# Pacing of the Pool queue's look-ahead row gathers against earlier gathers in the edge-gated GNN kernel

A Trainium2 kernel in raw Bass, reviewed for correctness before it was run.

## The reference

~~~python
import numpy as np
import jax
import jax.numpy as jnp
def _softmax(x, axis=-1):
    return jax.nn.softmax(x, axis=axis)
def _gelu(x):
    return jax.nn.gelu(x, approximate=True)
def _silu(x):
    return jax.nn.silu(x)
def _sigmoid(x):
    return jax.nn.sigmoid(x)
def _layernorm(x, axis=-1, eps=1e-05):
    m = jnp.mean(x, axis=axis, keepdims=True)
    v = jnp.var(x, axis=axis, keepdims=True)
    return (x - m) / jnp.sqrt(v + eps)
def _scatter_add(tgt, idx, src, axis=0):
    return tgt.at[idx].add(src)
def _segment_sum(src, seg, n):
    return jax.ops.segment_sum(src, seg, n)
kernel_name = 'mk_gnn_preln_d1_gnn_r8_15a96f'
def setup_inputs(seed: int=0):
    np.random.seed(seed)
    _w = jnp.asarray
    def _rec_inputs():
        import jax
        import jax.numpy as jnp
        _gk = jax.random.key(seed)
        x = -0.0005121 + 1.001 * jax.random.normal(jax.random.fold_in(_gk, 1), (12500, 64), jnp.float32)
        _s = jax.random.randint(jax.random.fold_in(_gk, 2), (200000,), 0, 12500, jnp.int32)
        _d = jax.random.randint(jax.random.fold_in(_gk, 3), (200000,), 0, 12500, jnp.int32)
        _loop = jnp.arange(12500, dtype=jnp.int32)
        src = jnp.concatenate([_s, _d, _loop])
        dst = jnp.concatenate([_d, _s, _loop])
        _o = jnp.argsort(dst, stable=True)
        src = src[_o]
        dst = dst[_o]
        edge_attr_32 = -5.3897e-05 + 0.999841 * jax.random.normal(jax.random.fold_in(_gk, 11), (412500, 32), jnp.float32)
        return (x, src, dst, edge_attr_32)
    x, src, dst, edge_attr_32 = _rec_inputs()
    def _L0_gnn_setup():
        import jax, jax.numpy as jnp
        import numpy as np
        N = 6250
        E = 100000
        IN_DIM = 64
        OUT_DIM = 64
        PE_DIM = 32
        HID = 64
        gelu = lambda t: jax.nn.gelu(t, approximate=False)
        key = jax.random.key(seed)
        ks = jax.random.split(key, 12)
        def lin(k, fan_in, fan_out):
            bound = 1.0 / np.sqrt(fan_in)
            kw, kb = jax.random.split(k)
            W = jax.random.uniform(kw, (fan_in, fan_out), jnp.float32, -bound, bound)
            b = jax.random.uniform(kb, (fan_out,), jnp.float32, -bound, bound)
            return (W, b)
        x = jax.random.normal(ks[0], (N, IN_DIM), jnp.float32)
        pe_val = jax.random.normal(ks[1], (E, PE_DIM), jnp.float32)
        pe_index = jax.random.randint(ks[2], (2, E), 0, N, jnp.int64 if jax.config.jax_enable_x64 else jnp.int32)
        W0, b0 = lin(ks[3], PE_DIM, HID)
        W1, b1 = lin(ks[4], HID, HID)
        W2, b2 = lin(ks[5], HID, HID)
        W3, b3 = lin(ks[6], HID, IN_DIM)
        Wo, bo = lin(ks[7], IN_DIM, OUT_DIM)
        return {'x': x, 'pe_val': pe_val, 'pe_index': pe_index, 'W0': W0, 'b0': b0, 'W1': W1, 'b1': b1, 'W2': W2, 'b2': b2, 'W3': W3, 'b3': b3, 'Wo': Wo, 'bo': bo}
    _L0_gnn_all = _L0_gnn_setup()
    _L0_gnn_in = {k: v for k, v in _L0_gnn_all.items() if k in ('W0', 'b0', 'W1', 'b1', 'W2', 'b2', 'W3', 'b3', 'Wo', 'bo')}
    del _L0_gnn_all
    return {'x': x, 'src': src, 'dst': dst, 'edge_attr_32': edge_attr_32, 'L0_gnn_W0': _L0_gnn_in['W0'], 'L0_gnn_b0': _L0_gnn_in['b0'], 'L0_gnn_W1': _L0_gnn_in['W1'], 'L0_gnn_b1': _L0_gnn_in['b1'], 'L0_gnn_W2': _L0_gnn_in['W2'], 'L0_gnn_b2': _L0_gnn_in['b2'], 'L0_gnn_W3': _L0_gnn_in['W3'], 'L0_gnn_b3': _L0_gnn_in['b3'], 'L0_gnn_Wo': _L0_gnn_in['Wo'], 'L0_gnn_bo': _L0_gnn_in['bo']}
def reference(x, src, dst, edge_attr_32, L0_gnn_W0, L0_gnn_b0, L0_gnn_W1, L0_gnn_b1, L0_gnn_W2, L0_gnn_b2, L0_gnn_W3, L0_gnn_b3, L0_gnn_Wo, L0_gnn_bo):
    import jax
    import jax.numpy as jnp
    def _L0_gnn_ref(x, pe_val, pe_index, W0, b0, W1, b1, W2, b2, W3, b3, Wo, bo):
        import jax, jax.numpy as jnp
        import numpy as np
        N = 6250
        E = 100000
        IN_DIM = 64
        OUT_DIM = 64
        PE_DIM = 32
        HID = 64
        gelu = lambda t: jax.nn.gelu(t, approximate=False)
        h0 = pe_val @ W0 + b0
        h = gelu(h0) @ W1 + b1
        h = gelu(h) @ W2 + b2
        h0 = h0 + h
        score = h0 @ W3 + b3
        src, dst = (pe_index[0], pe_index[1])
        msg = x[src] * score
        n = x.shape[0]
        sums = jax.ops.segment_sum(msg, dst, num_segments=n)
        cnt = jax.ops.segment_sum(jnp.ones((msg.shape[0], 1), msg.dtype), dst, num_segments=n)
        wV = sums / jnp.maximum(cnt, 1.0)
        return wV @ Wo + bo
    edge_index = jnp.stack([src, dst])
    h = jnp.maximum(_layernorm(x, axis=-1), 0.0)
    x = x + _L0_gnn_ref(h, edge_attr_32, edge_index, L0_gnn_W0, L0_gnn_b0, L0_gnn_W1, L0_gnn_b1, L0_gnn_W2, L0_gnn_b2, L0_gnn_W3, L0_gnn_b3, L0_gnn_Wo, L0_gnn_bo)
    return x
_drawn_inputs = setup_inputs
def setup_inputs(seed=0):
    import zlib
    import numpy as np
    out = dict(_drawn_inputs(seed))
    spreads = {}
    factors = {'L0_gnn_b0': 4.477,
     'L0_gnn_W1': 8.0,
     'L0_gnn_b1': 8.0,
     'L0_gnn_W2': 8.0,
     'L0_gnn_b2': 4.844,
     'L0_gnn_b3': 3.051}
    for name, (base, spread) in spreads.items():
        noise = np.random.default_rng([zlib.crc32(name.encode()), seed]).standard_normal(out[name].shape)
        drawn = base * np.exp(spread * noise) if base else spread * noise
        out[name] = jnp.asarray(drawn.astype(out[name].dtype))
    for name, factor in factors.items():
        out[name] = (out[name] * factor).astype(out[name].dtype)
    return out
~~~

## The kernel before

This version passed the check below.

~~~python
from contextlib import ExitStack
import concourse.bass as bass
from concourse import mybir
F32 = mybir.dt.float32
I32 = mybir.dt.int32
ALU = mybir.AluOpType
ACT = mybir.ActivationFunctionType
AX_X = mybir.AxisListType.X
P = 128
N = 12500
D = 64
DE = 32
E = 412500
TILES = 8
HALF = TILES // 2 * P
BLOCK = TILES * P
NB = -(-E // BLOCK)
LAST_TILES = TILES - (NB * BLOCK - E) // P
assert LAST_TILES >= TILES - 1
WIN = 64
DC = D + 1
NP = 125
NC = N // NP
LATE_TILES = 4
N_EARLY = N - LATE_TILES * NP
EP = N_EARLY // NC
EARLY_BLOCKS = -(-NB * (N_EARLY + NP) // N)
EPS = 1e-5
G_RING = 16
IDX_GROUP = 8
IDX_GROUPS = 4
IN_RING = 4
RAW = 6
LN_ROWS = 25
CHUNKS = -(-NB // P)
C_W1 = 0
C_W0 = C_W1 + P
C_FOLD = C_W0 + P
C_W3 = C_FOLD + D + DE + 1
C_B0 = C_W3 + D
C_B1 = C_B0 + 1
C_WO = C_B1 + 1
C_E = C_WO + DC
C_B3 = C_E + D + DE + 1
C_BO = C_B3 + D
C_ALL = C_BO + D
def edge_gated_layer(nc, x, edges, src, dst, dst_rows, weights, out):
    with ExitStack() as ctx:
        def sb(name, shape, dt=F32):
            return ctx.enter_context(nc.sbuf_tensor(name, shape, dt))
        def psum(name):
            return ctx.enter_context(nc.psum_tensor(name, [P, 512], F32))
        def sem(name):
            return ctx.enter_context(nc.semaphore(name))
        h_dram = nc.dram_tensor("h_rows", [N, D], F32, kind="Internal").ap()
        bounds_dram = nc.dram_tensor("block_bounds", [2, CHUNKS * P], I32, kind="Internal").ap()
        wp = sb("wp", [P, C_ALL])
        w_last = sb("w_last", [D + DE + 1, D])
        w1 = wp[:, C_W1:C_W1 + P]
        w0 = wp[0:2 * DE, C_W0:C_W0 + P]
        b0 = wp[:, C_B0:C_B0 + 1]
        wo = wp[0:DC, C_WO:C_WO + DC]
        bo = wp[0:NP, C_BO:C_BO + D]
        xs = sb("xs", [NP, NC, D])
        x_late = sb("x_late", [NP, LATE_TILES, D])
        y_late = sb("y_late", [NP, LATE_TILES, D])
        acc = sb("acc", [DC, N + WIN])
        ln_d = sb("ln_d", [P, 4, LN_ROWS, D])
        ln_sq = sb("ln_sq", [P, 2, LN_ROWS, D])
        ln_sum = sb("ln_sum", [P, 4, LN_ROWS])
        ln_var = sb("ln_var", [P, 4, LN_ROWS])
        ln_std = sb("ln_std", [P, 4, LN_ROWS])
        dst_i = sb("dst_i", [P, NB, TILES], I32)
        dst_rel = dst_i[:, :, :].bitcast(F32)
        rows_i = sb("rows_i", [P, 2, BLOCK], I32)
        bounds = sb("bounds", [P, 2, CHUNKS], I32)
        base_b = sb("base_b", [P, NB], I32)
        top = rows_i[0:1, 0, 0:NB]
        span = sb("span", [1, NB], I32)
        late = sb("late", [1, 1], I32)
        widest = sb("widest", [1, 1], I32)
        iota_i = sb("iota_i", [P, WIN], I32)
        iota = sb("iota", [P, WIN])
        idx = sb("idx", [P, IDX_GROUPS, IDX_GROUP, TILES], I32)
        pair = sb("pair", [2 * DE, IN_RING, HALF])
        act_in = sb("act_in", [D + DE + 1, IN_RING, 2, HALF])
        g1 = sb("g1", [P, 2, HALF])
        rows = sb("rows", [P, G_RING, TILES, D])
        hot = ln_sq[:, :, 0:TILES, :]
        msg = sb("msg", [P, 2, TILES, DC])
        fill = sb("fill", [P, 2])
        shifted = sb("shifted", [P, TILES])
        ps_h0 = [psum("ps_h0a"), psum("ps_h0b")]
        ps_h1 = [psum("ps_h1a"), psum("ps_h1b")]
        ps_s = [psum("ps_sa"), psum("ps_sb")]
        ps_w = [psum("ps_wa"), psum("ps_wb")]
        x_in = [sem(f"x_in{c}") for c in range(4)]
        x_late_in = sem("x_late_in")
        weights_in = sem("weights_in")
        rows_in = [sem(f"rows_in{c}") for c in range(2)]
        bounds_out = sem("bounds_out")
        base_in = sem("base_in")
        dst_in = sem("dst_in")
        h_out = sem("h_out")
        y_out = sem("y_out")
        set_up = sem("set_up")
        fill_ready = sem("fill_ready")
        ones_ready = sem("ones_ready")
        acc_zero = sem("acc_zero")
        ln_step = sem("ln_step")
        ln_centred = sem("ln_centred")
        ln_squared = sem("ln_squared")
        ln_var_ready = sem("ln_var_ready")
        ln_std_ready = sem("ln_std_ready")
        h_ready = sem("h_ready")
        raw_ready = sem("raw_ready")
        fold_done = sem("fold_done")
        w_last_ready = sem("w_last_ready")
        bounds_step = sem("bounds_step")
        bounds_ready = sem("bounds_ready")
        plan_ready = sem("plan_ready")
        pair_in = [sem(f"pair_in{s}") for s in range(IN_RING)]
        attr_in = [sem(f"attr_in{s}") for s in range(IN_RING)]
        idx_in = [sem(f"idx_in{q}") for q in range(IDX_GROUPS)]
        gathered = [sem(f"gathered{s}") for s in range(G_RING)]
        h0_done = sem("h0_done")
        g1_done = sem("g1_done")
        h1_done = sem("h1_done")
        g2_done = sem("g2_done")
        score_done = sem("score_done")
        gathers_begun = sem("gathers_begun")
        first_hot = sem("first_hot")
        added = sem("added")
        msg_done = sem("msg_done")
        sums_done = sem("sums_done")
        acc_done = sem("acc_done")
        win_hot = sem("win_hot")
        win_shift = sem("win_shift")
        windows_ended = sem("windows_ended")
        win_sums = sem("win_sums")
        x_biased = sem("x_biased")
        proj_done = sem("proj_done")
        cnt_ready = sem("cnt_ready")
        y_mul = sem("y_mul")
        y_ready = sem("y_ready")
        x_nodes = x.rearrange("(p c) d -> p c d", p=NP)
        h_nodes = h_dram.rearrange("(p c) d -> p c d", p=NP)
        y_nodes = out[0:N_EARLY, :].rearrange("(p c) d -> p c d", p=EP)
        LN_STEPS = NC // LN_ROWS
        jobs = [(LN_ROWS, NP)] * LN_STEPS + [(2 * TILES, P)] * (RAW // 2)
        ln_y = ln_d[0:EP, :, :, :].rearrange("p k n d -> p (k n) d")
        PER = 512 // DC
        groups = [(c, min(PER, NC - c)) for c in range(0, NC, PER)]
        def blocks_loop(eng, first, end, unroll, step):
            turns = (end - first) // unroll
            if turns < 2:
                turns = 0
            else:
                with eng.Fori(0, turns) as i:
                    for u in range(unroll):
                        step(i * unroll + (first + u), first + u)
            for b in range(first + turns * unroll, end):
                step(b, b)
        def uses(b, ring):
            return (b >> ring.bit_length() - 1) + 1
        def tiles_of(b):
            return LAST_TILES if isinstance(b, int) and b == NB - 1 else TILES
        block = ctx.enter_context(nc.Block())
        @block.sync
        def _(sp):
            def load_idx(group, part, n=IDX_GROUP):
                sp.dma_start(idx[:, part, 0:n, :],
                             src[bass.ds(group * IDX_GROUP, n), :, :].rearrange("b p t -> p b t")
                             ).then_inc(idx_in[part], 16)
            def load_pair(b, s):
                sp.dma_start(pair[:, s % IN_RING, :],
                             edges[one(b), :, :, :].rearrange("o g f j -> (o g f) j")
                             ).then_inc(pair_in[s % IN_RING], 16)
            def load_attr(b, s):
                sp.dma_start(act_in[D:D + DE, s % IN_RING, :, :],
                             edges[one(b), :, :, :].rearrange("o g f j -> f (o g) j")
                             ).then_inc(attr_in[s % IN_RING], 16)
            load_idx(0, 0)
            for c in range(LN_STEPS):
                cols = slice(c * LN_ROWS, (c + 1) * LN_ROWS)
                sp.dma_start(xs[:, cols, :], x_nodes[:, cols, :]).then_inc(x_in[c], 16)
            for part in range(1, IDX_GROUPS):
                load_idx(part, part)
            sp.dma_start(wp[:, :], weights).then_inc(weights_in, 16)
            for b in range(2):
                load_pair(b, b)
                load_attr(b, b)
            sp.dma_start(dst_i[:, :, :], dst).then_inc(dst_in, 16)
            for c in range(CHUNKS):
                n = len(range(c, NB, CHUNKS))
                if c >= 2:
                    sp.wait_ge(bounds_step, 1 + 2 * (c - 1))
                sp.dma_start(rows_i[0:n, c % 2, :], dst_rows[c:NB:CHUNKS, :]
                             ).then_inc(rows_in[c % 2], 16)
            for b in range(2, IN_RING):
                load_pair(b, b)
                load_attr(b, b)
            sp.dma_start(x_late[:, :, :], x[N_EARLY:N, :].rearrange("(t p) d -> p t d", p=NP)
                         ).then_inc(x_late_in, 16)
            sp.wait_ge(bounds_step, 1 + 2 * CHUNKS)
            sp.dma_start(bounds_dram.rearrange("m (p c) -> p m c", p=P), bounds[:, :, :]
                         ).then_inc(bounds_out, 16)
            sp.wait_ge(bounds_out, 16)
            sp.dma_start(base_b[:, :], bounds_dram[0:1, 0:NB].broadcast_to([P, NB])
                         ).then_inc(base_in, 16)
            sp.dma_start(top[:, :], bounds_dram[1:2, 0:NB]).then_inc(base_in, 16)
            def ahead(b, s):
                sp.wait_ge(h0_done, b + 1)
                load_pair(b + IN_RING, s + IN_RING)
                sp.wait_ge(score_done, b + 1)
                load_attr(b + IN_RING, s + IN_RING)
            GROUPS = -(-NB // IDX_GROUP)
            TURNS = GROUPS // IDX_GROUPS - 1
            def group_ahead(group, part, n=IDX_GROUP):
                for u in range(IDX_GROUP):
                    ahead(group * IDX_GROUP + u, u)
                sp.wait_ge(msg_done, group * IDX_GROUP + IDX_GROUP)
                load_idx(group + IDX_GROUPS, part, n)
            with sp.Fori(0, TURNS) as i:
                for part in range(IDX_GROUPS):
                    group_ahead(i * IDX_GROUPS + part, part)
            for group in range(TURNS * IDX_GROUPS, GROUPS - IDX_GROUPS):
                group_ahead(group, group % IDX_GROUPS,
                            min(IDX_GROUP, NB - (group + IDX_GROUPS) * IDX_GROUP))
            for b in range((GROUPS - IDX_GROUPS) * IDX_GROUP, NB - IN_RING):
                ahead(b, b)
            for half in range(2):
                k0, k1 = half * len(groups) // 2, (half + 1) * len(groups) // 2
                c0, c1 = groups[k0][0], sum(groups[k1 - 1])
                sp.wait_ge(y_ready, k1)
                sp.dma_start(y_nodes[:, c0:c1, :], ln_y[:, c0:c1, :]).then_inc(y_out, 16)
            sp.wait_ge(y_ready, len(groups) + 1)
            sp.dma_start(out[N_EARLY:N, :].rearrange("(t p) d -> p t d", p=NP), y_late[:, :, :]
                         ).then_inc(y_out, 16)
            sp.wait_ge(y_out, 16 * 3)
            sp.wait_ge(h_out, 16 * LN_STEPS)
        @block.gpsimd
        def _(pool):
            pool.iota(iota_i[:, :], pattern=[[1, WIN]], base=0, channel_multiplier=0
                      ).then_inc(set_up, 1)
            def gather(b, s, table):
                slot, part, at = s % G_RING, s // IDX_GROUP % IDX_GROUPS, s % IDX_GROUP
                if at == 0:
                    pool.wait_ge(idx_in[part], uses(b, IDX_GROUP * IDX_GROUPS) * 16)
                pool.sem_inc(gathers_begun, 1)
                for t in range(tiles_of(b)):
                    pool.indirect_dma_start(
                        rows[:, slot, t, :], None, table,
                        bass.IndirectOffsetOnAxis(ap=idx[:, part, at, t:t + 1], axis=0),
                    ).then_inc(gathered[slot], 16)
            for b in range(RAW):
                gather(b, b, x)
            pool.wait_ge(h_out, 16 * LN_STEPS)
            for b in range(RAW, G_RING):
                gather(b, b, h_dram)
            def gather_ahead(b, s):
                pool.wait_ge(msg_done, b + 1)
                pool.wait_ge(gathered[(s + G_RING - 1) % G_RING],
                             uses(b + G_RING - 1, G_RING) * 16 * TILES)
                gather(b + G_RING, s + G_RING, h_dram)
            blocks_loop(pool, 0, NB - G_RING, IDX_GROUP * IDX_GROUPS, gather_ahead)
        @block.scalar
        def _(act):
            def ln_act(k, n, parts):
                act.wait_ge(ln_centred, k + 1)
                if k >= 2:
                    act.wait_ge(ln_var_ready, k - 1)
                act.activation(ln_sq[0:parts, k % 2, 0:n, :], ln_d[0:parts, k % 4, 0:n, :],
                               ACT.Square).then_inc(ln_squared, 1)
            def ln_root(k, n, parts):
                act.wait_ge(ln_var_ready, k + 1)
                act.activation(ln_std[0:parts, k % 4, 0:n], ln_var[0:parts, k % 4, 0:n],
                               ACT.Sqrt).then_inc(ln_std_ready, 1)
            def store_h(k):
                act.wait_ge(h_ready, k + 1)
                cols = slice(k * LN_ROWS, (k + 1) * LN_ROWS)
                act.dma_start(h_nodes[:, cols, :], ln_d[0:NP, k % 4, :, :]).then_inc(h_out, 16)
            def gelus(b, s):
                act.wait_ge(h0_done, b + 1)
                act.activation(g1[:, s % 2, :], ps_h0[s % 2][:, :], ACT.Gelu, bias=b0
                               ).then_inc(g1_done, 1)
                act.wait_ge(h1_done, b + 1)
                for g in range(2):
                    act.activation(act_in[0:D, s % IN_RING, g, :],
                                   ps_h1[s % 2][g * D:(g + 1) * D, :], ACT.Gelu,
                                   bias=wp[g * D:(g + 1) * D, C_B1:C_B1 + 1]
                                   ).then_inc(g2_done, 1)
            act.wait_ge(fill_ready, 1)
            act.activation(act_in[D + DE:D + DE + 1, :, :, :].rearrange("p s g j -> p (s g j)"),
                           fill[D + DE:D + DE + 1, 1:2].to_broadcast([1, IN_RING * 2 * HALF]),
                           ACT.Copy).then_inc(ones_ready, 1)
            for k in range(LN_STEPS + 1):
                if k < LN_STEPS:
                    ln_act(k, *jobs[k])
                if k >= 1:
                    ln_root(k - 1, *jobs[k - 1])
                if k >= 2:
                    store_h(k - 2)
            store_h(LN_STEPS - 1)
            act.wait_ge(weights_in, 16)
            gelus(0, 0)
            act.activation(acc[:, :], fill[0:DC, 0:1].to_broadcast([DC, N + WIN]), ACT.Copy
                           ).then_inc(acc_zero, 1)
            for k in range(LN_STEPS, len(jobs) + 1):
                if k < len(jobs):
                    ln_act(k, *jobs[k])
                if k > LN_STEPS:
                    ln_root(k - 1, *jobs[k - 1])
            blocks_loop(act, 1, NB, IN_RING, gelus)
        @block.tensor
        def _(pe):
            pe.wait_ge(weights_in, 16)
            pe.matmul(ps_s[0][0:D + DE + 1, 0:D], wp[:, C_FOLD:C_FOLD + D + DE + 1],
                      wp[:, C_W3:C_W3 + D], start=True, stop=False)
            pe.matmul(ps_s[0][0:D + DE + 1, 0:D], wp[0:1, C_E:C_E + D + DE + 1],
                      wp[0:1, C_B3:C_B3 + D], start=False, stop=True).then_inc(fold_done, 1)
            def first(b, s):
                pe.wait_ge(pair_in[s % IN_RING], uses(b, IN_RING) * 16)
                pe.matmul(ps_h0[s % 2][:, :], w0, pair[:, s % IN_RING, :], start=True, stop=True
                          ).then_inc(h0_done, 1)
            def second(b, s):
                pe.wait_ge(g1_done, b + 1)
                pe.matmul(ps_h1[s % 2][:, :], w1, g1[:, s % 2, :], start=True, stop=True
                          ).then_inc(h1_done, 1)
            def last(b, s):
                pe.wait_ge(attr_in[s % IN_RING], uses(b, IN_RING) * 16)
                pe.wait_ge(g2_done, (b + 1) * 2)
                for t in range(TILES):
                    g, j = t % 2, t // 2
                    mm = pe.matmul(ps_s[s % 2][:, t * D:(t + 1) * D],
                                   act_in[:, s % IN_RING, g, j * P:(j + 1) * P],
                                   w_last[:, :], start=(t == 0), stop=(t == TILES - 1),
                                   skip_group_check=True)
                mm.then_inc(score_done, 1)
            def sums(b, s, window, onehot):
                n = tiles_of(b)
                for t in range(n):
                    last = pe.matmul(window, msg[:, s % 2, t, :], onehot[:, t, :],
                                     start=(t == 0), stop=(t == n - 1))
                return last
            def narrow(b, s):
                pe.wait_ge(msg_done, b + 1)
                if s == 0:
                    pe.wait_ge(first_hot, 1)
                sums(b, s, ps_w[s % 2][0:DC, 0:WIN], hot[:, s % 2, :, :]).then_inc(sums_done, 1)
            def wide(b, s):
                pe.wait_ge(msg_done, b + 1)
                spanned = pe.value_load(span[0:1, one(b)], min_val=0, max_val=N)
                with pe.Fori(0, (spanned >> WIN.bit_length() - 1) + 1) as w:
                    pe.wait_ge(win_hot, w + 1)
                    sums(b, s, ps_w[0][0:DC, 0:WIN], hot[:, 0, :, :]).then_inc(win_sums, 1)
            def project_early():
                pe.wait_ge(acc_done, 1)
                for k, (c, n) in enumerate(groups):
                    if k >= 2:
                        pe.wait_ge(y_mul, k - 1)
                    for j in range(n):
                        mm = pe.matmul(ps_h1[k % 2][0:EP, j * DC:(j + 1) * DC],
                                       acc[:, c + j:c + j + (EP - 1) * NC + 1:NC], wo,
                                       start=(j == 0), stop=(j == n - 1), skip_group_check=True)
                    mm.then_inc(proj_done, 1)
                pe.wait_ge(y_mul, len(groups))
            def project_late():
                pe.wait_ge(acc_done, 2)
                for t in range(LATE_TILES):
                    at = N_EARLY + t * NP
                    mm = pe.matmul(ps_h1[0][0:NP, t * DC:(t + 1) * DC], acc[:, at:at + NP], wo,
                                   start=(t == 0), stop=(t == LATE_TILES - 1), skip_group_check=True)
                mm.then_inc(proj_done, 1)
            def steps(first_block, end, summed):
                def step(b, s):
                    second(b, s)
                    first(b + 1, s + 1)
                    summed(b - 1, s - 1)
                    last(b, s)
                blocks_loop(pe, first_block, end, IN_RING, step)
            def finish(summed):
                second(NB - 1, NB - 1)
                summed(NB - 2, NB - 2)
                last(NB - 1, NB - 1)
                summed(NB - 1, NB - 1)
            first(0, 0)
            second(0, 0)
            first(1, 1)
            pe.wait_ge(w_last_ready, 1)
            pe.wait_ge(ones_ready, 1)
            last(0, 0)
            second(1, 1)
            first(2, 2)
            last(1, 1)
            pe.wait_ge(plan_ready, 1)
            flag = pe.value_load(widest[0:1, 0:1], min_val=0, max_val=N)
            with pe.If(flag < WIN):
                narrow(0, 0)
                steps(2, EARLY_BLOCKS + 1, narrow)
                project_early()
                steps(EARLY_BLOCKS + 1, NB - 1, narrow)
                finish(narrow)
            with pe.Else():
                wide(0, 0)
                steps(2, NB - 1, wide)
                finish(wide)
                project_early()
            project_late()
        @block.vector
        def _(dve):
            own = [0]
            def chained(ins):
                own[0] += 1
                ins.then_inc(ln_step, 1)
                dve.wait_ge(ln_step, own[0])
            dve.memset(fill[:, 0:1], 0.0)
            dve.memset(fill[:, 1:2], 1.0).then_inc(fill_ready, 1)
            dve.memset(msg[:, :, :, D:DC], 1.0)
            dve.memset(bounds[:, :, :], 0).then_inc(bounds_step, 1)
            dve.wait_ge(set_up, 1)
            dve.tensor_copy(iota[:, :], iota_i[:, :]).then_inc(set_up, 1)
            def source(k):
                if k < LN_STEPS:
                    return xs[:, k * LN_ROWS:(k + 1) * LN_ROWS, :]
                n = jobs[k][0]
                flat = rows[:, 0:RAW, :, :].rearrange("p b t d -> p (b t) d")
                return flat[:, (k - LN_STEPS) * n:(k - LN_STEPS + 1) * n, :]
            def centre(k):
                n, parts = jobs[k]
                d, s = ln_d[0:parts, k % 4, 0:n, :], ln_sum[0:parts, k % 4, 0:n]
                if k < LN_STEPS:
                    dve.wait_ge(x_in[k], 16)
                else:
                    per = RAW // (len(jobs) - LN_STEPS)
                    for b in range((k - LN_STEPS) * per, (k - LN_STEPS + 1) * per):
                        dve.wait_ge(gathered[b], 16 * TILES)
                    dve.wait_ge(h_out, 16 * LN_STEPS)
                chained(dve.tensor_reduce(s, source(k), AX_X, ALU.add))
                chained(dve.tensor_scalar(s, s, 1.0 / D, None, ALU.mult))
                dve.tensor_tensor(d, source(k), s.unsqueeze(2).to_broadcast([parts, n, D]),
                                  ALU.subtract).then_inc(ln_centred, 1)
            def variance(k):
                n, parts = jobs[k]
                v = ln_var[0:parts, k % 4, 0:n]
                dve.wait_ge(ln_squared, k + 1)
                chained(dve.tensor_reduce(v, ln_sq[0:parts, k % 2, 0:n, :], AX_X, ALU.add))
                dve.tensor_scalar(v, v, 1.0 / D, EPS, ALU.mult, ALU.add).then_inc(ln_var_ready, 1)
            def finish(k):
                n, parts = jobs[k]
                d, r = ln_d[0:parts, k % 4, 0:n, :], ln_std[0:parts, k % 4, 0:n]
                dve.wait_ge(ln_std_ready, k + 1)
                dve.wait_ge(ln_centred, k + 1)
                chained(dve.reciprocal(r, r))
                to = d if k < LN_STEPS else source(k)
                dve.scalar_tensor_tensor(out=to, in0=d, scalar=0.0,
                                         in1=r.unsqueeze(2).to_broadcast([parts, n, D]),
                                         op0=ALU.max, op1=ALU.mult
                                         ).then_inc(h_ready if k < LN_STEPS else raw_ready, 1)
            iota_tiles = iota[:, :].unsqueeze(1).to_broadcast([P, TILES, WIN])
            def one_hot(to, rel):
                return dve.tensor_tensor(to, rel.unsqueeze(2).to_broadcast([P, TILES, WIN]),
                                         iota_tiles, ALU.is_equal)
            def message(b, s):
                dve.wait_ge(score_done, b + 1)
                n = tiles_of(b)
                dve.wait_ge(gathered[s % G_RING], (uses(b, G_RING) - 1) * 16 * TILES + 16 * n)
                dve.tensor_tensor(msg[:, s % 2, 0:n, 0:D],
                                  ps_s[s % 2][:, 0:n * D].rearrange("p (t d) -> p t d", d=D),
                                  rows[:, s % G_RING, 0:n, :], ALU.mult).then_inc(msg_done, 1)
            def rel_of(b):
                return dst_rel[:, one(b), :].rearrange("p o t -> p (o t)")
            centre(0)
            for k in range(LN_STEPS):
                if k + 1 < LN_STEPS:
                    centre(k + 1)
                variance(k)
                finish(k)
            for c in range(CHUNKS):
                n = len(range(c, NB, CHUNKS))
                dve.wait_ge(rows_in[c % 2], 16 * (c // 2 + 1))
                if c == 0:
                    dve.wait_ge(bounds_step, 1)
                dve.tensor_reduce(bounds[0:n, 0, c:c + 1], rows_i[0:n, c % 2, :], AX_X, ALU.min
                                  ).then_inc(bounds_step, 1)
                dve.tensor_reduce(bounds[0:n, 1, c:c + 1], rows_i[0:n, c % 2, :], AX_X, ALU.max
                                  ).then_inc(bounds_step, 1)
            dve.wait_ge(fold_done, 1)
            dve.tensor_copy(w_last[:, :], ps_s[0][0:D + DE + 1, 0:D]).then_inc(w_last_ready, 1)
            centre(LN_STEPS)
            for k in range(LN_STEPS, len(jobs)):
                if k + 1 < len(jobs):
                    centre(k + 1)
                variance(k)
                finish(k)
                if k == LN_STEPS:
                    dve.wait_ge(raw_ready, 1)
                    message(0, 0)
            dve.wait_ge(base_in, 32)
            chained(dve.tensor_tensor(span[:, :], top[:, :], base_b[0:1, :], ALU.subtract))
            chained(dve.tensor_reduce(widest[:, :], span[:, :], AX_X, ALU.max))
            chained(dve.tensor_reduce(late[:, :], base_b[0:1, EARLY_BLOCKS:NB], AX_X, ALU.min))
            chained(dve.tensor_scalar(late[:, :], late[:, :], -1.0, float(N_EARLY + WIN - 1),
                                      ALU.mult, ALU.add))
            dve.tensor_tensor(widest[:, :], widest[:, :], late[:, :], ALU.max
                              ).then_inc(plan_ready, 1)
            dve.wait_ge(dst_in, 16)
            chained(dve.tensor_tensor(dst_rel, dst_i[:, :, :],
                                      base_b[:, :].unsqueeze(2).to_broadcast([P, NB, TILES]),
                                      ALU.subtract))
            dve.wait_ge(acc_zero, 1)
            dve.wait_ge(set_up, 2)
            dve.wait_ge(raw_ready, len(jobs) - LN_STEPS)
            dve.wait_ge(plan_ready, 1)
            def bias_residual():
                dve.tensor_tensor(xs[0:EP, :, :], xs[0:EP, :, :],
                                  bo[0:EP].unsqueeze(1).to_broadcast([EP, NC, D]), ALU.add
                                  ).then_inc(x_biased, 1)
                dve.wait_ge(x_late_in, 16)
                dve.tensor_tensor(x_late[:, :, :], x_late[:, :, :],
                                  bo.unsqueeze(1).to_broadcast([NP, LATE_TILES, D]), ALU.add
                                  ).then_inc(x_biased, 1)
            def output(k, got, n, parts, y, residual):
                dve.wait_ge(proj_done, k + 1)
                got = got[0:parts, 0:n * DC].rearrange("p (j d) -> p j d", d=DC)
                cnt = ln_sum[0:parts, k % 4, 0:n]
                dve.tensor_scalar(cnt.unsqueeze(2), got[:, :, D:DC], 1.0, None, ALU.max
                                  ).then_inc(cnt_ready, 1)
                dve.wait_ge(cnt_ready, 2 * k + 1)
                dve.reciprocal(cnt, cnt).then_inc(cnt_ready, 1)
                dve.wait_ge(cnt_ready, 2 * k + 2)
                dve.tensor_tensor(y, got[:, :, 0:D], cnt.unsqueeze(2).to_broadcast([parts, n, D]),
                                  ALU.mult).then_inc(y_mul, 1)
                dve.wait_ge(y_mul, k + 1)
                dve.tensor_tensor(y, y, residual, ALU.add).then_inc(y_ready, 1)
            def output_early():
                dve.sem_inc(acc_done, 1)
                dve.wait_ge(x_biased, 2)
                for k, (c, n) in enumerate(groups):
                    output(k, ps_h1[k % 2], n, EP, ln_y[:, c:c + n, :], xs[0:EP, c:c + n, :])
            def output_late():
                dve.sem_inc(acc_done, 1)
                output(len(groups), ps_h1[0], LATE_TILES, NP, y_late[:, :, :], x_late[:, :, :])
            def add_window(b, s):
                base = dve.value_load(base_b[0:1, one(b)], min_val=0, max_val=N - 1)
                dve.wait_ge(sums_done, b + 1)
                if s > 0:
                    dve.wait_ge(added, b)
                place = acc[:, bass.ds(base, WIN)]
                dve.tensor_tensor(place, place, ps_w[s % 2][0:DC, 0:WIN], ALU.add
                                  ).then_inc(added, 1)
            def narrow(b, s):
                one_hot(hot[:, s % 2, :, :], rel_of(b))
                message(b, s)
            def program_narrow():
                one_hot(hot[:, 0, :, :], rel_of(0)).then_inc(first_hot, 1)
                narrow(1, 1)
                add_window(0, 0)
                bias_residual()
                def step(b, s):
                    narrow(b, s)
                    add_window(b - 1, s - 1)
                blocks_loop(dve, 2, EARLY_BLOCKS + 1, G_RING, step)
                dve.wait_ge(added, EARLY_BLOCKS)
                output_early()
                blocks_loop(dve, EARLY_BLOCKS + 1, NB, G_RING, step)
                add_window(NB - 1, NB - 1)
                dve.wait_ge(added, NB)
            def wide(b, s):
                if s > 0:
                    message(b, s)
                base = dve.value_load(base_b[0:1, one(b)], min_val=0, max_val=N - 1)
                spanned = dve.value_load(span[0:1, one(b)], min_val=0, max_val=N)
                dve.tensor_copy(shifted[:, :], rel_of(b)).then_inc(win_shift, 1)
                with dve.Fori(0, (spanned >> WIN.bit_length() - 1) + 1) as w:
                    dve.wait_ge(win_shift, w * 2 + 1)
                    one_hot(hot[:, 0, :, :], shifted[:, :]).then_inc(win_hot, 1)
                    dve.wait_ge(win_hot, w + 1)
                    dve.tensor_scalar(shifted[:, :], shifted[:, :], float(-WIN), None, ALU.add
                                      ).then_inc(win_shift, 1)
                    dve.wait_ge(win_sums, w + 1)
                    at = nc.s_assert_within(
                        base + w * WIN, min_val=0, max_val=N,
                        skip_runtime_bounds_check_because="w * WIN is at most the block's span")
                    place = acc[:, bass.ds(at, WIN)]
                    dve.tensor_tensor(place, place, ps_w[0][0:DC, 0:WIN], ALU.add
                                      ).then_inc(win_shift, 1)
                dve.wait_ge(win_shift, ((spanned >> WIN.bit_length() - 1) + 1) * 2 + 1)
                dve.sem_inc(windows_ended, 1)
                dve.sem_clear(win_shift)
                dve.sem_clear(win_hot)
                dve.sem_clear(win_sums)
            flag = dve.value_load(widest[0:1, 0:1], min_val=0, max_val=N)
            with dve.If(flag < WIN):
                program_narrow()
            with dve.Else():
                bias_residual()
                wide(0, 0)
                blocks_loop(dve, 1, NB, G_RING, wide)
                output_early()
            output_late()
def one(b):
    return bass.ds(b, 1)
def kernel(x, src, dst, edge_attr_32, L0_gnn_W0, L0_gnn_b0, L0_gnn_W1, L0_gnn_b1, L0_gnn_W2,
           L0_gnn_b2, L0_gnn_W3, L0_gnn_b3, L0_gnn_Wo, L0_gnn_bo):
    import numpy as np
    import concourse.bacc as bacc
    from concourse.bass_utils import run_bass_kernel_spmd
    def padded(a, value):
        out = np.full((NB * BLOCK, *a.shape[1:]), value, a.dtype)
        out[:E] = a
        return out
    src, dst = np.asarray(src), np.asarray(dst)
    edges = padded(np.asarray(edge_attr_32), 0).reshape(NB, 2, HALF, DE).transpose(0, 1, 3, 2)
    tiled = lambda a: a.reshape(NB, 2, TILES // 2, P).transpose(0, 3, 2, 1).reshape(NB, P, TILES)
    dst_all = padded(dst, N)
    w = np.zeros((P, C_ALL), np.float32)
    for g in range(2):
        w[g * D:(g + 1) * D, C_W1 + g * D:C_W1 + (g + 1) * D] = L0_gnn_W1
        w[g * DE:(g + 1) * DE, C_W0 + g * D:C_W0 + (g + 1) * D] = L0_gnn_W0
        w[g * D:(g + 1) * D, C_W3:C_W3 + D] = L0_gnn_W3
        w[g * D:(g + 1) * D, C_B0] = L0_gnn_b0
        w[g * D:(g + 1) * D, C_B1] = L0_gnn_b1
    w[0:D, C_FOLD:C_FOLD + D] = np.asarray(L0_gnn_W2).T
    w[0:D, C_FOLD + D:C_FOLD + D + DE] = np.asarray(L0_gnn_W0).T
    w[0:D, C_FOLD + D + DE] = L0_gnn_b0
    w[D:2 * D, C_FOLD + D + DE] = L0_gnn_b2
    w[0:D, C_WO:C_WO + D] = L0_gnn_Wo
    w[D, C_WO + D] = 1.0
    w[0, C_E + D + DE] = 1.0
    w[0, C_B3:C_B3 + D] = L0_gnn_b3
    w[:, C_BO:C_BO + D] = L0_gnn_bo
    arrays = {
        "x": np.ascontiguousarray(x),
        "edges": np.ascontiguousarray(edges),
        "src": np.ascontiguousarray(tiled(padded(src, 0))),
        "dst": np.ascontiguousarray(tiled(dst_all).transpose(1, 0, 2)),
        "dst_rows": dst_all.reshape(NB, BLOCK),
        "weights": w,
    }
    nc = bacc.Bacc("TRN2", target_bir_lowering=False, num_devices=1)
    args = {n: nc.dram_tensor(f"in_{n}", a.shape, mybir.dt.from_np(a.dtype), kind="ExternalInput").ap()
            for n, a in arrays.items()}
    out = nc.dram_tensor("out", (N, D), F32, kind="ExternalOutput").ap()
    edge_gated_layer(nc, **args, out=out)
    got = run_bass_kernel_spmd(nc, [{f"in_{n}": a for n, a in arrays.items()}], core_ids=[0])
    return got.results[0]["out"]
~~~

## The change

The Pool engine keeps a ring of 16 row slots filled, with eight indirect gathers per block of 1024 edges. Before it refills the slot that block b has freed, it waits for that block's message and for the newest issued block, b + 15, to have landed. The change loosens the second wait by one DMA's worth, so Pool can start on the next block while the last gather of the newest block is still finishing. The aim is to keep the DMA queue from running dry between blocks, with every consumer's own wait left as it was.

~~~diff
--- before.py
+++ after.py
@@ -260,9 +260,9 @@
                 gather(b, b, h_dram)
             def gather_ahead(b, s):
                 pool.wait_ge(msg_done, b + 1)
                 pool.wait_ge(gathered[(s + G_RING - 1) % G_RING],
-                             uses(b + G_RING - 1, G_RING) * 16 * TILES)
+                             uses(b + G_RING - 1, G_RING) * 16 * TILES - 16)
                 gather(b + G_RING, s + G_RING, h_dram)
             blocks_loop(pool, 0, NB - G_RING, IDX_GROUP * IDX_GROUPS, gather_ahead)
         @block.scalar
         def _(act):
~~~

## The check

The check is the build for the chip, then a run in the instruction-level simulator with its race detector on. The run must end, and the outputs must be finite and agree with the reference within bounds. The ways it can end:

A. it passes
B. a data race: two accesses to the same memory (SBUF, PSUM or DRAM) that nothing orders, a PSUM bank conflict among them
C. a semaphore race: a wait that different increments can meet, or an increment or clear that is not ordered with a wait and can change what the wait sees
D. deadlock or hang: instructions wait on each other for ever, whether the build finds the cycle, the simulator stops, or the run times out
E. NaN or inf turns up in an output or on the way
F. wrong values: finite, but they differ from the reference by more than the check allows
G. a read of memory that was never written or still holds another tile's data, or an access out of bounds
H. the build refuses the kernel: no space, an operand or instruction that the hardware rules do not allow, or a check of the builder such as low-precision accumulation
I. the chip stops the program with an error

## The review, before the run

Only the second wait in `gather_ahead` changes. Every other instruction, buffer and count is that of the version that passed.

**What the new threshold means.** Each block but the last issues eight `indirect_dma_start` calls, all with `.then_inc(gathered[slot], 16)`, so a slot's semaphore rises by 128 per such use.
- At b = 0, `uses(15, 16)` is 1, and Pool waits for `gathered[15]` ≥ 112 where 128 will arrive.
- At b = 1, slot 0 is in its second use and starts from 128, so the wait is for 240 of 256.
- The same shape repeats on all 387 trips: 12 turns of 32, then b = 384 to 386. Block 401 is the last one awaited, and it has all eight tiles, so no trip waits for a full count.

**Rows ring (data).** `gather(b + G_RING, ...)` writes slot s % 16. Its previous reader is `message(b)`, and `pool.wait_ge(msg_done, b + 1)` orders that read before the write. The possibly unfinished gather of block b + 15 writes the neighbouring slot. DVE still waits for the full count before reading: `(uses(b, G_RING) - 1) * 16 * TILES + 16 * n`. For block 402, n is 7 and exactly seven gathers are issued. Safe.

**Index ring.** SP reloads a part of `idx` only after `msg_done` reaches `group * IDX_GROUP + IDX_GROUP`. Every gather that read that part has landed by then. Safe.

**Reuse of `gathered[slot]`.** The next increments to a slot follow `msg_done` of its previous block. That in turn follows DVE's full wait, so uses do not overlap. Safe.

**Deadlock.** The threshold is lower than one that was reached, and Pool still issues in the same order. Nothing new can block.

**Build.** A subtraction in a register-based wait value is already used in `message`. Shapes and space are untouched.

**Values.** Every byte consumed is still guarded by a full count, so the arithmetic is identical. The PSUM banks and the one-hot, window and projection paths are untouched.

**The wait itself.** Eight DMAs increment one semaphore, and no wait stands between their issues. The Trainium skill's page "DMA: Bandwidth & Descriptors" says that DMAs sharing a queue are not ordered in completion. It adds that each increment of 16 is a sum of per-engine completions, and that an intermediate value does not say which bytes have landed.

A threshold of 112 out of 128 can therefore be met by any seven of the eight gathers, or by partial completions of all eight. The old value, 128, needs every increment and has only one way to be met. A detector that asks which increments release a wait finds no single answer here, even though no data depends on it.

The rest of the kernel keeps to that discipline:
- `x_in` has one semaphore per chunk.
- `pair_in`, `attr_in`, `idx_in` and `rows_in` have at most one DMA in flight per semaphore.
- `h_out`, `base_in` and `y_out` are shared but awaited only at their totals of 64, 32 and 48.

The changed line is the only wait on a shared DMA semaphore below its outstanding total. The first occurrence is at b = 0 on `gathered[15]`, after the prologue has issued blocks 0 to 15.

**The remaining doubt.** If the detector treats the Pool queue's completions as first-in, first-out, 112 always means the first seven gathers. Then the kernel passes with unchanged output.

**Least trusted place:** `uses(b + G_RING - 1, G_RING) * 16 * TILES - 16`.

Chances: A 25%, B 3%, C 68%, D 1%, E 0.5%, F 0.5%, G 0.5%, H 1%, I 0.5%.

Forecast: C.

## The result

The version failed with a semaphore race.

~~~text
SemaphoreRace: Pool (I-6799) waits for semaphore $156 gathered15 >= 112, which can be met by Pool (I-1075) (incremented it to 16), Pool (I-1078) (incremented it to 32), Pool (I-1081) (incremented it to 48), Pool (I-1084) (incremented it to 64), Pool (I-1087) (incremented it to 80), Pool (I-1090) (incremented it to 96), Pool (I-1093) (incremented it to 112) and also by Pool (I-1078) (incremented it to 32), Pool (I-1081) (incremented it to 48), Pool (I-1084) (incremented it to 64), Pool (I-1087) (incremented it to 80), Pool (I-1090) (incremented it to 96), Pool (I-1093) (incremented it to 112), Pool (I-1096) (incremented it to 128): on hardware the wait may pass after either.
~~~

## The repair

A later version passed the same check. Against the failing version:

~~~diff
--- before.py
+++ after.py
@@ -247,6 +247,9 @@
                 slot, part, at = s % G_RING, s // IDX_GROUP % IDX_GROUPS, s % IDX_GROUP
                 if at == 0:
                     pool.wait_ge(idx_in[part], uses(b, IDX_GROUP * IDX_GROUPS) * 16)
+                if s > 0:
+                    pool.wait_ge(gathered[(s - 1) % G_RING],
+                                 uses(b - 1, G_RING) * 16 * TILES)
                 pool.sem_inc(gathers_begun, 1)
                 for t in range(tiles_of(b)):
                     pool.indirect_dma_start(
@@ -260,8 +263,6 @@
                 gather(b, b, h_dram)
             def gather_ahead(b, s):
                 pool.wait_ge(msg_done, b + 1)
-                pool.wait_ge(gathered[(s + G_RING - 1) % G_RING],
-                             uses(b + G_RING - 1, G_RING) * 16 * TILES - 16)
                 gather(b + G_RING, s + G_RING, h_dram)
             blocks_loop(pool, 0, NB - G_RING, IDX_GROUP * IDX_GROUPS, gather_ahead)
         @block.scalar
~~~

## Which parts matter

Each of these was run through the same check:

- only the part of the repair at lines 250 to 250 (from `pool.sem_inc(gathers_begun, 1)`) of the failing version: failed with a semaphore race, as before
- only the part of the repair at lines 263 to 264 (from `pool.wait_ge(gathered[(s + G_RING - 1) % G_RING],`) of the failing version: passed the check

## Why

**The fault.** The line at fault is the changed threshold in `gather_ahead`: `uses(b + G_RING - 1, G_RING) * 16 * TILES - 16`. Pool issues each block but the last, which has seven tiles and is not awaited here, as eight `indirect_dma_start` calls, all carrying `.then_inc(gathered[slot], 16)`, with no wait between them. One use of a slot therefore adds 8 × 16 = 128 to its semaphore. The changed wait asks for 16 less than that while all eight increments may still be outstanding.

**Arithmetic of the message.** At b = 0 the slot is (0 + 15) % 16 = 15 and `uses(15, 16)` is 1, so the wait is for 128 − 16 = 112 on `gathered15`. Pool's later waits on that slot ask for at least 256 − 16 = 240, so the reported wait is the one at b = 0.

The eight increments listed, I-1075 to I-1096, take the semaphore from 0 to 128. They are the slot's first use, which is block 15, the last one issued by the prologue.

The tool names two sets that reach 112. One is I-1075 to I-1093, the first seven gathers. The other is I-1078 to I-1096, the last seven. In the first case the eighth gather may be unfinished, in the second case the first. The value 112 therefore does not say which gathers have landed. At 128 every increment is needed, so only one set can meet the wait, and the version before the change passed with that value.

**What the repair does.** It has two parts, and the runs separate them.
- Removing the short wait at lines 263 to 264 passed on its own. This is the part that removes the fault.
- Adding the full-count wait inside `gather` while keeping the short wait failed with a semaphore race as before. The ambiguous wait is still executed, and in `gather_ahead` it stands before the call that contains the new one.

The added wait is thus not needed for the check. In `gather_ahead` it works out to the original condition: `gather(b + G_RING, s + G_RING, h_dram)` waits on `gathered[(s + G_RING - 1) % G_RING]` for `uses(b + G_RING - 1, G_RING) * 16 * TILES`, with no 16 subtracted. It also paces the prologue, from the second block on, where no block waited for an earlier block's gathers before. It restores the throttle that the plain removal drops.

**Cure or silence.** Removal cures the race, because the wait with two meanings is gone. No buffer loses protection.
- A slot's refill still follows `pool.wait_ge(msg_done, b + 1)`.
- DVE's `message` still waits for the full count of its slot before it reads `rows`.
- SP reloads `idx` only after `msg_done`.

**What is not settled.** The runs do not show whether pacing Pool by the newest block matters for speed, or for the room that descriptors have on a chip. They also do not show how the detector would judge later trips, since only one race is printed. Dropping only the `- 16` gives back the version before the change, which passed.

## On a chip

By the code, no wrong value should result on a chip: the short wait guards no data, because DVE waits for the full count before it reads `rows` and Pool refills a slot only after `msg_done`. The Trainium skill's page "DMA: Bandwidth & Descriptors" supports the checker's objection, since an intermediate semaphore value does not tell which bytes have landed, so the wait may pass with any of the eight gathers incomplete. Whether the looser pacing could itself do harm is not shown.

## The review in hindsight

The review forecast C and named the line, the semaphore and the trip that the tool reported: `gathered[15]` at b = 0, with a threshold of 112.

The deciding step was to keep two questions apart. It first closed the data paths through `msg_done` and the full wait in `message`. It then asked which increments can release the wait: "A threshold of 112 out of 128 can therefore be met by any seven of the eight gathers". Its comparison with the other shared semaphores, `h_out`, `base_in` and `y_out`, which are awaited only at their totals, showed that the changed line alone departed from the pattern.

Its stated doubt, that the detector might treat the Pool queue's completions as first-in, first-out, is answered by the message: the tool also lists the set without the first gather. No real flaw stands out.

## What to carry to other kernels

When a change lowers a wait on a semaphore that several DMAs in flight share, compare the threshold with the total of all increments outstanding at that point. Below the total, different subsets may be able to meet the wait, and the check can report a semaphore race even where no data depends on it. Wait for the full total; before dropping the wait instead, check that other waits order every reader and writer, and that nothing else, such as the room for descriptors, relies on its pacing. Here a full-count wait placed after the ambiguous one did not help, because the ambiguous one was still executed first.
